# A change to a kernel

A Trainium2 kernel in Tile for eight cores. Each change is traced through the code before it is run; then its result is given, and at the end why.

## The inputs

From the reference program:

~~~python
kernel_name = 'mk_flamingo_gated_d1_seqx_r4_a3a7af'
~~~

The reference program's inputs, by name, type and shape, before any split over the cores:

~~~text
x: bfloat16 [16, 256, 256]
ctx_1024: bfloat16 [16, 256, 256]
g_xattn: bfloat16 [1]
g_ffn: bfloat16 [1]
L0_xattn_wq: bfloat16 [256, 256]
L0_xattn_wk: bfloat16 [256, 256]
L0_xattn_wv: bfloat16 [256, 256]
L0_ffn_Wg: bfloat16 [8, 256]
L0_ffn_W1: bfloat16 [8, 704, 256]
L0_ffn_W2: bfloat16 [8, 704, 256]
L0_ffn_W3: bfloat16 [8, 256, 704]
~~~

## The kernel

This version passes the check below.

~~~python
import concourse.bass as bass
from concourse import mybir
from concourse.dve_ops import TENSOR_MUL_SAT, TENSOR_SCALAR_MUL_SAT
from concourse.libnrt import ArmIdentity, fabric_of
F32 = mybir.dt.float32
BF = mybir.dt.bfloat16
FH = mybir.dt.float16
I32 = mybir.dt.int32
U32 = mybir.dt.uint32
AF = mybir.ActivationFunctionType
ALU = mybir.AluOpType
AX = mybir.AxisListType
ET = mybir.EngineType
GROUPS = [list(range(8))]
BIG = 3.0e38
def input_shard_spec():
    ax = ("core_a", "core_b", "hbm")
    return {
        "x": (ax, None, None),
        "ctx_1024": (ax, None, None),
        "L0_ffn_W1": (ax, None, None),
        "L0_ffn_W2": (ax, None, None),
        "L0_ffn_W3": (ax, None, None),
    }
def chip_arms():
    arms = {}
    for k in range(128):
        a = ArmIdentity(k, n=128)
        arms[a.logical] = a
    return arms
def kernel(tc, ins, outs):
    nc = tc.nc
    x_d, c_d = ins["x"], ins["ctx_1024"]
    w1_d, w2_d, w3_d = ins["L0_ffn_W1"], ins["L0_ffn_W2"], ins["L0_ffn_W3"]
    out_d = outs[0]
    V, A, G, T, SP = nc.vector, nc.scalar, nc.gpsimd, nc.tensor, nc.sync
    arms, fab = chip_arms(), fabric_of(None)
    def root_of(arm):
        t = arms[arm.logical - arm.logical % 8].pa
        return t, fab.reachable_engines(arm.pa.rid, arm.pa.se_id, t.rid, t.se_id)
    with tc.sbuf_pool(name="sb", bufs=1) as sb, tc.psum_pool(name="ps", bufs=1) as pp:
        def tl(name, shape, dt, **kw):
            return sb.tile(shape, dt, name=name, **kw)
        bank = [pp.tile([128, 512], F32, name=f"bank{i}") for i in range(8)]
        def bv(i, dt=F32):
            return bank[i][:] if dt == F32 else bank[i][:].bitcast(dt)
        cyc = [0, 1, 2, 3, 4, 5]
        def nxt():
            i = cyc.pop(0)
            cyc.append(i)
            return i
        with tc.manual_schedule(engines={ET.PE, ET.Activation, ET.DVE, ET.Pool}):
            wc = tl("wc", [128, 11, 256], BF, tag="r3")
            w3 = tl("w3", [128, 2, 704], BF, tag="r0")
            gx = tl("gx", [128, 2], BF)
            wg = tl("wg", [8, 256], BF)
            def warm(n, i=None):
                for _ in range(n):
                    T.matmul(bv(7)[:, 64:512] if i is None else bv(i), lhsT=zz[:, 0:128], rhs=zz[:, 0:448 if i is None else 512], start=True, stop=True)
            wqk = tl("wqk", [128, 3, 2, 256], BF, tag="r2")
            xb = tl("xb", [128, 2, 2, 256], BF)
            cb = tl("cb", [128, 2, 2, 256], BF)
            for i, nm in ((0, "L0_xattn_wq"), (1, "L0_xattn_wk")):
                (SP, A)[i].dma_start(out=wqk[:, i, :, :], in_=ins[nm][:, :].rearrange("(t p) h -> p t h", p=128))
            A.dma_start(out=cb[:].rearrange("p b j d -> p b (j d)"), in_=c_d[:, :, :].rearrange("b (p j) d -> p b (j d)", j=2))
            SP.dma_start(out=wc[:, 1:6, :], in_=w1_d[0, 0:640, :].rearrange("(p j) d -> p j d", j=5))
            A.dma_start(out=xb[:].rearrange("p b j d -> p b (j d)"), in_=x_d[:, :, :].rearrange("b (p j) d -> p b (j d)", j=2))
            SP.dma_start(out=wqk[:, 2, :, :], in_=ins["L0_xattn_wv"][:, :].rearrange("(t p) h -> p t h", p=128))
            SP.dma_start(out=wc[:, 6:11, :], in_=w2_d[0, 0:640, :].rearrange("(p j) d -> p j d", j=5))
            SP.dma_start(out=w3[:], in_=w3_d[0, :, :].rearrange("(t p) h -> p t h", p=128))
            cs, xs = [cb[:, b] for b in range(2)], [xb[:, b] for b in range(2)]
            idb = tl("idb", [128, 128], BF)
            idh = tl("idh", [128, 128], FH)
            ones = tl("ones", [128, 128], BF)
            tri = tl("tri", [128, 128], BF)
            io256 = tl("io256", [128, 256], BF)
            io512 = tl("io512", [128, 512], FH)
            io8 = tl("io8", [128, 8], F32)
            iof = tl("iof", [128, 512], F32, tag="q1")
            zz = tl("zz", [128, 512], BF)
            mh = tl("mh", [128, 4], F32)
            z8 = tl("z8", [128, 8], F32)
            ci = tl("ci", [128, 4], I32)
            wT = tl("wT", [128, 22, 128], BF)
            w3T = tl("w3T", [128, 6, 2, 128], BF)
            WT1 = tl("WT1", [128, 8, 1536], BF)
            WT2 = tl("WT2", [128, 8, 1280], BF)
            W3 = tl("W3", [128, 8, 1536], BF)
            ev = tl("ev", [128, 7, 2, 2, 256], BF)
            V.memset(zz[:], 0.0)
            V.memset(mh[:], -0.5)
            V.memset(z8[:], 0.0)
            for i, v in enumerate((1, 2, 256, 768)):
                V.memset(ci[:, i:i + 1], v)
            dum = tl("dum", [128, 2], F32)
            A.activation(out=dum[:], in_=mh[:, 0:2], func=AF.Tanh)
            G.memset(ones[:], 1.0)
            G.affine_select(out=idb[:], in_=ones[:], compare_op=ALU.is_equal, fill=0.0, base=0,
                            pattern=[[1, 128]], channel_multiplier=-1)
            G.dma_start(out=wg[:], in_=ins["L0_ffn_Wg"][:, :])
            G.dma_start(out=wc[0:64, 0, :], in_=w1_d[0, 640:704, :])
            G.dma_start(out=wc[64:128, 0, :], in_=w2_d[0, 640:704, :])
            G.memset(w3T[64:128, 5, :, :], 0.0)
            G.dma_start(out=gx[:, 0:1], in_=ins["g_xattn"][:].unsqueeze(0).broadcast_to([128, 1]))
            G.dma_start(out=gx[:, 1:2], in_=ins["g_ffn"][:].unsqueeze(0).broadcast_to([128, 1]))
            G.tensor_copy(out=idh[:], in_=idb[:])
            G.affine_select(out=tri[:], in_=ones[:], compare_op=ALU.is_ge, fill=0.0, base=0,
                            pattern=[[1, 128]], channel_multiplier=-1)
            for i in range(6):
                T.matmul(bv(i), lhsT=zz[:, 0:128], rhs=zz[:], start=True, stop=True)
            why = "a group has 256 tokens and 512 pairs"
            _, cr = nc.values_load_multi_w_load_instructions(
                ci[0:1, 0:4], engines=(ET.Activation, ET.DVE, ET.PE), min_val=1, max_val=768, skip_runtime_bounds_check_because=why)
            c1, c2, c256, c768 = cr
            gs = tl("gs", [8, 1], F32)
            wgc = tl("wgc", [8, 256], BF)
            wgf = tl("wgf", [8, 256], F32, tag="io512")
            wgh = tl("wgh", [8, 2, 256], BF)
            wgT = tl("wgT", [128, 2, 2, 8], BF)
            A.activation(out=wgc[:], in_=wg[:], func=AF.Identity, scale=-1.0 / 256, accum_out=gs[:])
            A.activation(out=wgh[:, 0, :], in_=wg[:], func=AF.Identity, bias=gs[:])
            th = tl("th", [128, 2], F32)
            G.tensor_scalar(out=wgf[:], in0=wg[:], scalar1=gs[:], scalar2=None, op0=ALU.add)
            G.tensor_tensor(out=wgh[:, 1, :], in0=wgf[:], in1=wgh[:, 0, :], op=ALU.subtract)
            wcoll = tc.collective(replica_groups=GROUPS, shared_outs=[WT1[:], WT2[:], W3[:]], sems=3, stream="w")
            wcc = wcoll.__enter__()
            def w_tr(blocks, p):
                for i, (t, j) in enumerate(blocks):
                    T.transpose(p[:, i * 128:(i + 1) * 128], wc[:, j, t * 128:(t + 1) * 128], idb[:])
            def w_out(eng, o0, n, p):
                eng(out=wT[:, o0:o0 + n, :].rearrange("p j q -> p (j q)"), in_=p[:, 0:n * 128])
            wqkT = tl("wqkT", [128, 3, 2, 256], BF, tag="r1")
            cx = [tl(f"cx{b}", [128, 2, 2, 2, 128], BF) for b in range(2)]
            def tr_qkv(i, p):
                for ht in range(2):
                    for dt in range(2):
                        T.transpose(p[:, ht * 256 + dt * 128: ht * 256 + dt * 128 + 128],
                                    wqk[:, i, dt, ht * 128:(ht + 1) * 128], idb[:])
            def tr_cx(b, w, p):
                src = (cs[b], xs[b])[w]
                for dt in range(2):
                    for j in range(2):
                        o = ((w * 2 + dt) * 2 + j) * 128
                        T.transpose(p[:, o:o + 128], src[:, j, dt * 128:(dt + 1) * 128], idb[:])
            def cx_out(b, w, p):
                A.copy(out=cx[b][:, w, :, :, :].rearrange("p t j q -> p (t j q)"), in_=p[:, w * 512:w * 512 + 512])
            for i, bk in ((1, 1), (0, 2)):
                tr_qkv(i, bv(bk, BF)[:, 0:512])
                V.tensor_copy(out=wqkT[:, i, :, :].rearrange("p a b -> p (a b)"), in_=bv(bk, BF)[:, 0:512])
            warm(1, 6)
            pm = [bv(m)[:, 0:256] for m in (4, 7)]
            for m in range(2):
                for k in range(2):
                    T.matmul(pm[m], lhsT=wqkT[:, 1, k, m * 128:(m + 1) * 128], rhs=wqkT[:, 0, k, :], start=k == 0, stop=k == 1)
            tr_cx(0, 0, bv(3, BF))
            tr_cx(1, 0, bv(0, BF))
            st = tl("st", [128, 4, 6], F32)
            mv = tl("mv", [128, 4, 2], F32)
            rs = tl("rs", [128, 4], F32)
            ms = tl("ms", [128, 2], F32)
            Mh = tl("Mh", [128, 2, 2, 256], BF, tag="q0")
            def x_stat(*qs):
                for q in qs:
                    V.bn_stats(out=st[:, q, :], in_=xs[q // 2][:, q % 2, :])
            def x_agg(b):
                for q in (b * 2, b * 2 + 1):
                    V.bn_aggr(out=mv[:, q, :], in_=st[:, q, :])
            def x_rs(b):
                r = rs[:, b * 2:b * 2 + 2]
                V.tensor_scalar(out=r, in0=mv[:, b * 2:b * 2 + 2, 1], scalar1=1e-5, scalar2=None, op0=ALU.add)
                G.tensor_tensor(out=r, in0=r, in1=mh[:, 0:2], op=ALU.pow)
            for m in range(2):
                V.tensor_reduce(out=ms[:, m:m + 1], in_=pm[m], axis=AX.X, op=ALU.add)
            V.tensor_scalar(out=ms[:], in0=ms[:], scalar1=-1.0 / 256, scalar2=None, op0=ALU.mult)
            V.tensor_copy(out=cx[0][:, 0, :, :, :].rearrange("p t j q -> p (t j q)"), in_=bv(3, BF)[:, 0:512])
            for m in range(2):
                A.activation(out=Mh[:, 0, m, :], in_=pm[m], func=AF.Identity, bias=ms[:, m:m + 1])
            for m in range(2):
                V.scalar_tensor_tensor(out=Mh[:, 1, m, :], in0=pm[m], scalar=ms[:, m:m + 1],
                                       in1=Mh[:, 0, m, :], op0=ALU.add, op1=ALU.subtract)
            for t in range(2):
                w_tr([(t, j) for j in range(1, 6)], bv(1 + t, BF))
            w_tr([(0, 0), (1, 0)], bv(6, BF)[:, 768:1024])
            w_out(A.copy, 7, 5, bv(2, BF))
            for dt in range(2):
                for j in range(2):
                    T.transpose(bv(5, BF)[:, (dt * 2 + j) * 128:(dt * 2 + j) * 128 + 128], xs[0][:, j, dt * 128:(dt + 1) * 128], idb[:])
            w_out(V.tensor_copy, 2, 5, bv(1, BF))
            V.tensor_copy(out=cx[0][:, 1, :, :, :].rearrange("p t j q -> p (t j q)"), in_=bv(5, BF)[:, 0:512])
            cx_out(1, 0, bv(0, BF))
            w_out(A.copy, 0, 2, bv(6, BF)[:, 768:1024])
            tr_qkv(2, bv(6, BF)[:, 0:512])
            for hl in range(2):
                for dt in range(2):
                    T.transpose(bv(6, BF)[:, 512 + (hl * 2 + dt) * 8:512 + (hl * 2 + dt) * 8 + 8], wgh[:, hl, dt * 128:(dt + 1) * 128], idb[0:8, 0:8])
            x_stat(0, 1)
            winc1 = wcc.remote_dma_broadcast_einops(
                WT1[:], wT[:, 0:12, :].rearrange("p j q -> p (j q)"), remote_sem=wcc.sems[0], repeat="R p f -> S p R f")
            GW = [tl(f"GW{b}", [128, 2, 2, 256], BF) for b in range(2)]
            vv = [tl(f"vv{b}", [128, 2, 256], FH) for b in range(2)]
            Pt = [tl(f"P{b}", [128, 2, 256], FH) for b in range(2)]
            nb = [tl(f"nb{b}", [128, 2], F32) for b in range(2)]
            sm = [tl(f"sm{b}", [128, 2], F32) for b in range(2)]
            wu = tl("wu", [128, 2, 16], BF)
            vw = [tl(f"vw{b}", [128, 2, 2, 8], FH) for b in range(2)]
            pGv = [bv(i).rearrange("p (m d) -> p m d", m=2) for i in (3, 0)]
            pv = [bv(4 + b) for b in range(2)]
            plv = [[bv(1)[:, 0:256], bv(2)[:, 0:256]], [bv(0)[:, 0:256], bv(1)[:, 0:256]]]
            pu = bv(6)[:, 128:144]
            def gw_mm(b):
                for m in range(2):
                    n = 0
                    for hl in range(2):
                        for k in range(2):
                            T.matmul(pGv[b][:, m, :], lhsT=Mh[:, hl, k, m * 128:(m + 1) * 128],
                                     rhs=cx[b][:, 0, k, :, :].rearrange("p j q -> p (j q)"), start=n == 0, stop=n == 3)
                            n += 1
            def gw_hi(b):
                A.copy(out=GW[b][:, 0, :, :], in_=pGv[b])
            def gw_lo(b):
                V.tensor_tensor(out=GW[b][:, 1, :, :], in0=pGv[b], in1=GW[b][:, 0, :, :], op=ALU.subtract)
            def logits(b, hl):
                for j in range(2):
                    for k in range(2):
                        T.matmul(plv[b][j], lhsT=cx[b][:, 1, k, j, :], rhs=GW[b][:, hl, k, :], start=hl + k == 0, stop=hl + k == 2)
            def s_red(b, j):
                V.tensor_reduce(out=nb[b][:, j:j + 1], in_=plv[b][j], axis=AX.X, op=ALU.max)
            def s_exp(b, j):
                V.scalar_tensor_tensor(out=nb[b][:, j:j + 1], in0=nb[b][:, j:j + 1], scalar=-1.0,
                                       in1=rs[:, b * 2 + j:b * 2 + j + 1], op0=ALU.mult, op1=ALU.mult)
                A.activation(out=Pt[b][:, j, :], in_=plv[b][j], func=AF.Exp, bias=nb[b][:, j:j + 1],
                             scale=rs[:, b * 2 + j:b * 2 + j + 1], accum_out=sm[b][:, j:j + 1])
            def vw_evac(b):
                ps = bv(6 + b)
                V.tensor_copy(out=vw[b][:, 0, :, :].rearrange("p j e -> p (j e)"), in_=ps[:, 0:16])
                V.tensor_tensor(out=vw[b][:, 1, :, :].rearrange("p j e -> p (j e)"), in0=ps[:, 0:16],
                                in1=vw[b][:, 0, :, :].rearrange("p j e -> p (j e)"), op=ALU.subtract)
            def pv_mm(b):
                for j in range(2):
                    for k in range(2):
                        T.matmul(pv[b][:, j * 256:(j + 1) * 256], lhsT=cx[b][:, 0, k, j, :], rhs=wqk[:, 2, k, :], start=k == 0, stop=k == 1)
            def vv_out(b):
                A.copy(out=vv[b][:].rearrange("p j d -> p (j d)"), in_=pv[b])
            def vw_mm(b):
                ps = bv(6 + b)
                for j in range(2):
                    n = 0
                    for k in range(2):
                        for hl in range(2):
                            T.matmul(ps[:, j * 8:j * 8 + 8], lhsT=cx[b][:, 0, k, j, :], rhs=wu[:, hl, k * 8:k * 8 + 8], start=n == 0, stop=n == 3)
                            n += 1
            gw_mm(0)
            gw_hi(0)
            A.copy(out=wqkT[:, 2, :, :].rearrange("p a b -> p (a b)"), in_=bv(6, BF)[:, 0:512])
            tr_cx(1, 1, bv(7, BF))
            gw_mm(1)
            gw_hi(1)
            gw_lo(0)
            V.tensor_copy(out=wgT[:].rearrange("p a b c -> p (a b c)"), in_=bv(6, BF)[:, 512:544])
            x_agg(0)
            x_rs(0)
            x_stat(2)
            logits(0, 0)
            logits(0, 1)
            s_red(0, 0)
            s_red(0, 1)
            G.iota(iof[:], pattern=[[1, 512]], base=1, channel_multiplier=0,
                   allow_small_or_imprecise_dtypes=True)
            G.tensor_scalar(out=io8[:], in0=iof[:, 0:8], scalar1=-1.0, scalar2=None, op0=ALU.add)
            G.tensor_copy(out=io256[:], in_=iof[:, 0:256])
            G.tensor_copy(out=io512[:], in_=iof[:])
            cx_out(1, 1, bv(7, BF))
            A.activation(out=th[:], in_=gx[:], func=AF.Tanh)
            s_exp(0, 0)
            s_exp(0, 1)
            for m in range(2):
                n = 0
                for k in range(2):
                    for hl in range(2):
                        T.matmul(pu[:, m * 8:m * 8 + 8], lhsT=wqkT[:, 2, k, m * 128:(m + 1) * 128], rhs=wgT[:, hl, k, :],
                                 start=n == 0, stop=n == 3)
                        n += 1
            V.tensor_copy(out=wu[:, 0, :], in_=pu)
            V.tensor_tensor(out=wu[:, 1, :], in0=pu, in1=wu[:, 0, :], op=ALU.subtract)
            w_tr([(0, j) for j in range(6, 11)], bv(3, BF))
            w_out(A.copy, 12, 5, bv(3, BF))
            pv_mm(0)
            vw_mm(0)
            w_tr([(1, j) for j in range(6, 11)], bv(7, BF))
            gw_lo(1)
            logits(1, 0)
            logits(1, 1)
            w3p, w3q = bv(5, BF), bv(0, BF)[:, 0:512]
            def w3_tr(js):
                for j in js:
                    for dt in range(2):
                        o = (j * 2 + dt) * 128
                        if j < 4:
                            T.transpose(w3p[:, o:o + 128], w3[:, dt, 0:640].rearrange("p (q j) -> p j q", j=5)[:, j, :], idb[:])
                        elif j == 4:
                            T.transpose(w3q[:, o - 1024:o - 896], w3[:, dt, 0:640].rearrange("p (q j) -> p j q", j=5)[:, j, :], idb[:])
                        else:
                            T.transpose(w3q[0:64, o - 1024:o - 896], w3[:, dt, 640:704], idb[:])
            def w3_out(a, n, eng):
                if a < 4:
                    eng(out=w3T[:, a:a + n, :, :].rearrange("p j t q -> p (j t q)"), in_=w3p[:, a * 256:(a + n) * 256])
                else:
                    eng(out=w3T[:, 4, :, :].rearrange("p t q -> p (t q)"), in_=w3q[:, 0:256])
                    eng(out=w3T[0:64, 5, :, :].rearrange("p t q -> p (t q)"), in_=w3q[0:64, 256:512])
            def w3_send():
                wi = wcc.remote_dma_broadcast_einops(
                    W3[:], w3T[:].rearrange("p j t q -> p (j t q)"), remote_sem=wcc.sems[2], repeat="R p f -> S p R f")
                wcc.wait_inc(wcc.sems[0], winc1, acquire=[WT1[:]])
                wcc.wait_inc(wcc.sems[1], winc2, acquire=[WT2[:]])
                wcc.wait_inc(wcc.sems[2], wi, acquire=[W3[:]])
                wcoll.__exit__(None, None, None)
            PT = [tl(f"PT{b}", [128, 2, 2, 128], FH) for b in range(2)]
            x1 = [tl(f"x1_{b}", [128, 2, 256], F32) for b in range(2)]
            xtb = [tl(f"xtb{b}", [128, 2, 256], BF) for b in range(2)]
            S = [tl(f"S{b}", [128, 2, 8, 256], BF) for b in range(2)]
            rank = [tl(f"rank{b}", [128, 24], F32) for b in range(2)]
            oh = [tl(f"oh{b}", [128, 2, 2, 8], BF) for b in range(2)]
            wts = [tl(f"wts{b}", [128, 2, 2], F32) for b in range(2)]
            po_ = [None, None]
            mx8 = [tl(f"mx8{b}", [128, 2, 8], F32) for b in range(2)]
            ix8 = [tl(f"ix8{b}", [128, 2, 8], U32) for b in range(2)]
            msk = [tl(f"msk{b}", [128, 2, 8], BF) for b in range(2)]
            posm = [tl(f"posm{b}", [128, 2, 8], F32) for b in range(2)]
            st2 = [tl(f"st2{b}", [128, 2, 6], F32) for b in range(2)]
            mv2 = [tl(f"mv2{b}", [128, 2, 2], F32) for b in range(2)]
            rs2 = [tl(f"rs2{b}", [128, 2], F32) for b in range(2)]
            nbm = [tl(f"nbm{b}", [128, 2], F32) for b in range(2)]
            nbi = [tl(f"nbi{b}", [128, 2, 8], I32) for b in range(2)]
            bas = [tl(f"bas{b}", [128, 8], F32) for b in range(2)]
            def st_scale(b, j):
                V.reciprocal(out=sm[b][:, j:j + 1], in_=sm[b][:, j:j + 1])
                V.tensor_scalar(out=Pt[b][:, j, :], in0=Pt[b][:, j, :], scalar1=sm[b][:, j:j + 1], scalar2=th[:, 0:1],
                                op0=ALU.mult, op1=ALU.mult)
            pPT = [[bv(2, FH)[:, 0:256], bv(5, FH)[:, 256:512]], [bv(2, FH)[:, 0:256], bv(2, FH)[:, 256:512]]]
            def st_tr(b, j):
                for kt in range(2):
                    T.transpose(pPT[b][j][:, kt * 128:kt * 128 + 128], Pt[b][:, j, kt * 128:(kt + 1) * 128], idh[:])
            def st_pt(b, j, eng):
                eng(out=PT[b][:, j, :, :].rearrange("p a c -> p (a c)"), in_=pPT[b][j])
            def st_pv(b):
                po_[b] = [bv((4, 5)[b])[:, 0:256], bv((3, 5)[b])[:, 256:512]]
                ps = bv(6 + b)
                for j in range(2):
                    o = ps[:, 16 + j * 8:24 + j * 8]
                    n = 0
                    for k in range(2):
                        for hl in range(2):
                            T.matmul(o, lhsT=cx[b][:, 1, k, j, :], rhs=wgT[:, hl, k, :], start=n == 0, stop=False)
                            n += 1
                    for kt in range(2):
                        for hl in range(2):
                            n += 1
                            T.matmul(o, lhsT=PT[b][:, j, kt, :], rhs=vw[b][:, hl, kt, :], start=False, stop=n == 8)
            def st_pvo(b):
                po = po_[b]
                for j in range(2):
                    T.matmul(po[j], lhsT=idb[:], rhs=xs[b][:, j, :], start=True, stop=False)
                    for kt in range(2):
                        T.matmul(po[j], lhsT=PT[b][:, j, kt, :], rhs=vv[b][:, kt, :], start=False, stop=kt == 1)
            def st_top(b):
                ps = bv(6 + b)
                for j in range(2):
                    V.max(out=mx8[b][:, j, :], in_=ps[:, 16 + j * 8:24 + j * 8])
                for j in range(2):
                    V.max_index(out=ix8[b][:, j, :], in_max=mx8[b][:, j, :], in_values=ps[:, 16 + j * 8:24 + j * 8])
            def st_oh(b):
                V.tensor_tensor(out=oh[b][:], in0=io8[:].unsqueeze(1).unsqueeze(1).broadcast_to([128, 2, 2, 8]),
                                in1=ix8[b][:, :, 0:2].unsqueeze(3).broadcast_to([128, 2, 2, 8]), op=ALU.is_equal)
                V.tensor_tensor(out=msk[b][:], in0=oh[b][:, :, 0, :], in1=oh[b][:, :, 1, :], op=ALU.add)
            def st_rank(b):
                ps = bv(6 + b)
                T.matmul(ps[:, 32:40], lhsT=tri[:], rhs=msk[b][:, 0, :], start=True, stop=True)
                T.matmul(ps[:, 40:48], lhsT=tri[:], rhs=msk[b][:, 1, :], start=True, stop=False)
                T.matmul(ps[:, 40:48], lhsT=ones[:], rhs=msk[b][:, 0, :], start=False, stop=True)
                for j in range(2):
                    T.matmul(ps[:, 48:56], lhsT=ones[:], rhs=msk[b][:, j, :], start=j == 0, stop=j == 1)
            def st_stat(b):
                for j in range(2):
                    V.bn_stats(out=st2[b][:, j, :], in_=po_[b][j])
            def st_agg(b):
                for j in range(2):
                    V.bn_aggr(out=mv2[b][:, j, :], in_=st2[b][:, j, :])
                V.tensor_scalar(out=rs2[b][:], in0=mv2[b][:, :, 1], scalar1=1e-5, scalar2=None, op0=ALU.add)
                G.tensor_tensor(out=rs2[b][:], in0=rs2[b][:], in1=mh[:, 0:2], op=ALU.pow)
            def st_pos(b):
                ps = bv(6 + b)
                V.tensor_tensor(out=posm[b][:], in0=ps[:, 32:48].rearrange("p (j e) -> p j e", j=2), in1=msk[b][:], op=ALU.mult)
                V.tensor_scalar(out=nbi[b][:, 0, :], in0=ps[:, 48:56], scalar1=1.0, scalar2=None, op0=ALU.max)
            def st_rcopy(b):
                A.copy(out=rank[b][:], in_=bv(6 + b)[:, 32:56])
            def st_nbm(b):
                V.scalar_tensor_tensor(out=nbm[b][:], in0=mv2[b][:, :, 0], scalar=-1.0, in1=rs2[b][:], op0=ALU.mult, op1=ALU.mult)
            def st_xtb(b, js=(0, 1)):
                for j in js:
                    if b == 1 or j == 0:
                        V.tensor_scalar(out=xtb[b][:, j, :], in0=po_[b][j], scalar1=rs2[b][:, j:j + 1], scalar2=nbm[b][:, j:j + 1],
                                        op0=ALU.mult, op1=ALU.add)
                        continue
                    A.activation(out=xtb[b][:, j, :], in_=po_[b][j], func=AF.Identity, bias=nbm[b][:, j:j + 1], scale=rs2[b][:, j:j + 1])
            def st_x1(b):
                if b == 0:
                    for j in range(2):
                        A.copy(out=x1[b][:, j, :], in_=po_[b][j])
                else:
                    A.copy(out=x1[b][:].rearrange("p j d -> p (j d)"), in_=bv(5))
            def st_bas(b):
                cnt = rank[b][:, 16:24]
                V.tensor_tensor_scan(out=bas[b][:], data0=cnt, data1=z8[:], initial=0.0, op0=ALU.add, op1=ALU.add)
                V.tensor_tensor(out=bas[b][:], in0=bas[b][:], in1=cnt, op=ALU.subtract)
                V.tensor_copy(out=nbi[b][:, 1, :], in_=bas[b][:])
                V.scalar_tensor_tensor(out=wts[b][:], in0=mx8[b][:, :, 0:2], scalar=th[:, 1:2],
                                       in1=rs2[b][:].unsqueeze(2).broadcast_to([128, 2, 2]), op0=ALU.mult, op1=ALU.mult)
            def st_S(b, eng, es):
                for e in es:
                    for j in range(2):
                        eng.tensor_scalar(out=S[b][:, j, e, :], in0=io256[:], scalar1=posm[b][:, j, e:e + 1], scalar2=None, op0=ALU.is_equal)
            def load_regs(b, row, engines, lo, hi):
                r = []
                for i in range(2):
                    _, q = nc.values_load_multi_w_load_instructions(
                        nbi[b][0:1, row, i * 4:i * 4 + 4], engines=engines, min_val=lo, max_val=hi, skip_runtime_bounds_check_because=why)
                    r += list(q)
                return r
            def set_shapes(b, en):
                n = load_regs(b, 0, (en.engine,), 1, 256)
                for i in (0, 4):
                    if en is T:
                        T.move_shape([T.shape_register(b * 8 + i + q) for q in range(4)],
                                     [[(c1, n[i + q]), (c1, c1), (c1, c1), (c1, c1)] for q in range(4)])
                    else:
                        en.move_shape([en.shape_register(b * 16 + i + q) for q in range(4)],
                                      [[(c1, n[i + q]), (c256, c2), (c1, c1), (c1, c1)] for q in range(4)])
                        en.move_shape([en.shape_register(b * 16 + 8 + i + q) for q in range(4)],
                                      [[(c1, n[i + q]), (c768, c2), (c1, c1), (c1, c1)] for q in range(4)])
            hp = [tl(f"h{e}", [128, 6, 3, 256], BF, tag=f"r{e}") for e in range(5)]
            hs = [hp[e // 3][:, :, e % 3, :] for e in range(15)]
            yT = [tl(f"yT{b}", [128, 2, 768], BF, tag=f"GW{b}") for b in range(2)]
            Sw = []
            swT = [tl(f"swT{b}", [128, 4, 2, 128], BF, tag=f"q{b}") for b in range(2)]
            yv = [None, None]
            pos = [tl(f"pos{b}", [128, 2, 2], F32) for b in range(2)]
            tmp = tl("tmp", [128, 2, 2, 8], F32)
            xgs = {}
            def gather(g, e, bk=None, full=False):
                Rn = T.shape_register(g * 8 + e)
                p = bv(nxt() if bk is None else bk).rearrange("p (t n) -> p t n", t=2)
                for dt in range(2):
                    for j in range(2):
                        T.matmul(p[:, dt, :].shape_from_register(Rn), lhsT=xtb[g][:, j, dt * 128:(dt + 1) * 128],
                                 rhs=S[g][:, j, e, :].shape_from_register(Rn), start=j == 0, stop=j == 1)
                xg = tl("xg", [128, 2, 256], BF, tag="xg", bufs=12)
                R = A.shape_register(g * 16 + e)
                if full:
                    A.copy(out=xg[:], in_=p)
                else:
                    A.activation(out=xg[:].shape_from_register(R), in_=p.shape_from_register(R), func=AF.Copy)
                xgs[g, e] = xg
            def ffn_m(g, e, up):
                Rn = T.shape_register(g * 8 + e)
                xg = xgs[g, e]
                h = hs[(g * 8 + e) % 15]
                for pr in range(3):
                    p = bv(nxt()).rearrange("p (q n) -> p q n", q=2)
                    for q in range(2):
                        i = pr * 2 + q
                        for k in range(2):
                            if i == 5:
                                lw = WT1[:, e, k * 128 + 64 * up:k * 128 + 64 * up + 128]
                            elif up:
                                lw = WT2[:, e, (k * 5 + i) * 128:(k * 5 + i + 1) * 128]
                            else:
                                lw = WT1[:, e, (2 + k * 5 + i) * 128:(3 + k * 5 + i) * 128]
                            T.matmul(p[:, q, :].shape_from_register(Rn), lhsT=lw, rhs=xg[:, k, :].shape_from_register(Rn), start=k == 0, stop=k == 1)
                    hv = h[:, pr * 2:pr * 2 + 2, 0:256]
                    if up:
                        R2 = V.shape_register(g * 16 + 8 + e)
                        V.custom_op(TENSOR_MUL_SAT, out=hv.shape_from_register(R2), in0=p.shape_from_register(V.shape_register(g * 16 + e)),
                                    in1=hv.shape_from_register(R2), s0=BIG, s1=-BIG)
                    else:
                        A.activation(out=hv.shape_from_register(A.shape_register(g * 16 + 8 + e)),
                                     in_=p.shape_from_register(A.shape_register(g * 16 + e)), func=AF.Silu)
            def gate(g, e):
                ffn_m(g, e, 0)
            def up(g, e):
                ffn_m(g, e, 1)
            ysem = tc.alloc_semaphore("ysem")
            def ffn_b(g, es, base):
                for e in es:
                    Rn = T.shape_register(g * 8 + e)
                    Wv = W3[:, e, :].rearrange("p (j t q) -> p j t q", t=2, q=128)
                    i = nxt()
                    p = bv(i).rearrange("p (t n) -> p t n", t=2)
                    for dt in range(2):
                        for blk in range(6):
                            T.matmul(p[:, dt, :].shape_from_register(Rn), lhsT=Wv[:, blk, dt, :],
                                     rhs=hs[(g * 8 + e) % 15][:, blk, 0:256].shape_from_register(Rn), start=blk == 0, stop=blk == 5)
                    with tc.tile_critical(name="y_out", done={(ysem, 1): [bank[i], yT[g]]}):
                        V.custom_op(TENSOR_SCALAR_MUL_SAT, out=yT[g][:, :, bass.ds(base[e], 256)].shape_from_register(V.shape_register(g * 16 + 8 + e)),
                                    in0=p.shape_from_register(V.shape_register(g * 16 + e)),
                                    s0=1.0, s1=1.0, imm2=BIG).then_inc(ysem, 1)
            def sw_pos(g):
                t = rank[g][:, 0:16].rearrange("p (j e) -> p j e", j=2)
                G.tensor_tensor(out=t, in0=t, in1=bas[g][:].unsqueeze(1).broadcast_to([128, 2, 8]), op=ALU.add)
                G.tensor_tensor(out=tmp[:], in0=t.unsqueeze(2).broadcast_to([128, 2, 2, 8]), in1=oh[g][:], op=ALU.mult)
                for w in (4, 2):
                    G.tensor_tensor(out=tmp[:, :, :, 0:w], in0=tmp[:, :, :, 0:w], in1=tmp[:, :, :, w:2 * w], op=ALU.add)
                G.tensor_tensor(out=pos[g][:].unsqueeze(3), in0=tmp[:, :, :, 0:1], in1=tmp[:, :, :, 1:2], op=ALU.add)
            def sw_build(g, j):
                if not Sw:
                    t = tl("Sw", [128, 2, 2, 2, 512], BF, tag="S0")
                    Sw.extend(t[:, q] for q in range(2))
                for k in range(2):
                    V.tensor_scalar(out=Sw[g][:, k, j, :], in0=io512[:], scalar1=pos[g][:, j, k:k + 1], scalar2=wts[g][:, j, k:k + 1],
                                    op0=ALU.is_equal, op1=ALU.mult)
                G.tensor_tensor(out=Sw[g][:, 0, j, :], in0=Sw[g][:, 0, j, :], in1=Sw[g][:, 1, j, :], op=ALU.add)
            def sw_tr(g, engs):
                for hf in range(2):
                    p = bv(nxt(), BF)[:, 0:512]
                    for j in range(2):
                        for s in range(2):
                            c = (s * 2 + j) * 128
                            T.transpose(p[:, c:c + 128], Sw[g][:, 0, j, (hf * 2 + s) * 128:(hf * 2 + s + 1) * 128], idb[:])
                    engs[hf](out=swT[g][:, hf * 2:hf * 2 + 2, :, :].rearrange("p a b c -> p (a b c)"), in_=p)
            def y_tr(g):
                yv[g] = tl(f"yv{g}", [128, 4, 256], BF, tag=("cb", "cx0")[g])
                for s in range(4):
                    p = bv(nxt(), BF)[:, 0:256]
                    for dt in range(2):
                        T.transpose(p[:, dt * 128:(dt + 1) * 128], yT[g][:, dt, s * 128:(s + 1) * 128], idb[:])
                    (V.tensor_copy if s % 2 == 0 else A.copy)(out=yv[g][:, s, :], in_=p)
            def combine(g, j):
                po = bv(nxt())[:, 0:256]
                for s in range(4):
                    T.matmul(po, lhsT=swT[g][:, s, j, :], rhs=yv[g][:, s, :], start=s == 0, stop=s == 3)
                res = tl(f"res{g}_{j}", [128, 256], BF, tag=("P0", "P1", "vv0", "vv1")[g * 2 + j])
                V.tensor_tensor(out=res[:], in0=po, in1=x1[g][:, j, :], op=ALU.add)
                return res
            ov = out_d[:, :, :].rearrange("(r b) (p j) d -> b j p r d", b=2, j=2)
            def send(g, pieces):
                res = [combine(g, j) for j in range(2)]
                for arm in tc.SwitchCoreId([ET.Pool], n=128):
                    r = arm.logical % 8
                    if r == 0:
                        cc.wait_entry_barrier(synchronizes=[ev[:]])
                        tot = sum(bin(root_of(arms[arm.logical + q])[1]).count("1") for q in range(1, 8))
                        for j, p0, p1, sem in pieces:
                            cc.wait_inc(cc.sems[sem], tot, acquire=[ev[p0:p1, :, g, j, :]])
                        continue
                    t, m = root_of(arm)
                    for j, p0, p1, sem in pieces:
                        cc.remote_dma(ev[p0:p1, r - 1, g, j, :], res[j][p0:p1, :], remote_sem=cc.sems[sem],
                                      pid=t.pnc, routing_id=t.rid, dma_engine_mask=m)
                for j in range(2):
                    A.dma_start(out=ov[g, j][:, 0, :], in_=res[j][:])
                for j, p0, p1, sem in pieces:
                    SP.dma_start(out=ov[g, j][p0:p1, 1:8], in_=ev[p0:p1, :, g, j, :])
            vv_out(0)
            st_scale(0, 0)
            st_scale(0, 1)
            st_tr(0, 0)
            st_pt(0, 0, A.copy)
            st_tr(0, 1)
            st_pt(0, 1, A.copy)
            vw_evac(0)
            s_red(1, 0)
            s_red(1, 1)
            x_stat(3)
            x_agg(1)
            x_rs(1)
            st_pv(0)
            st_pvo(0)
            pv_mm(1)
            vv_out(1)
            w_out(A.copy, 17, 5, bv(7, BF))
            winc2 = wcc.remote_dma_broadcast_einops(
                WT2[:], wT[:, 12:22, :].rearrange("p j q -> p (j q)"), remote_sem=wcc.sems[1], repeat="R p f -> S p R f")
            st_top(0)
            st_oh(0)
            s_exp(1, 0)
            s_exp(1, 1)
            st_rank(0)
            w3_tr(range(0, 6))
            st_stat(0)
            st_agg(0)
            st_pos(0)
            warm(6, 1)
            st_S(0, V, (0,))
            set_shapes(0, T)
            set_shapes(0, A)
            st_S(0, G, (5,))
            st_nbm(0)
            st_xtb(0)
            A.activation(out=dum[:], in_=th[:], func=AF.Silu)
            gather(0, 0, 1)
            st_S(0, V, (1,))
            w3_out(0, 2, V.tensor_copy)
            w3_out(2, 2, V.tensor_copy)
            w3_out(4, 2, A.copy)
            st_scale(1, 0)
            st_scale(1, 1)
            vw_mm(1)
            st_S(0, V, (2,))
            st_x1(0)
            st_rcopy(0)
            gather(0, 1, 5)
            st_tr(1, 0)
            st_tr(1, 1)
            V.tensor_copy(out=PT[1][:].rearrange("p j a c -> p (j a c)"), in_=bv(2, FH)[:, 0:512])
            vw_evac(1)
            w3_send()
            st_S(0, G, (6,))
            cyc[:] = [0, 6, 4, 3, 1]
            gate(0, 0)
            gather(0, 2)
            gate(0, 1)
            st_pv(1)
            st_S(0, V, (3, 4, 7))
            st_top(1)
            cyc.append(2)
            gather(0, 3)
            st_pvo(1)
            gate(0, 2)
            st_oh(1)
            st_stat(1)
            st_agg(1)
            gate(0, 3)
            st_rank(1)
            gather(0, 4)
            st_pos(1)
            st_rcopy(1)
            cyc.append(7)
            st_bas(0)
            st_nbm(1)
            st_xtb(1)
            gather(0, 5)
            gate(0, 4)
            st_S(1, V, (0, 1))
            st_S(1, G, (3, 4, 5, 6, 7))
            set_shapes(0, V)
            gather(0, 6)
            set_shapes(1, T)
            gate(0, 5)
            st_S(1, V, (2,))
            st_bas(1)
            gather(0, 7)
            set_shapes(1, A)
            gate(0, 6)
            gather(1, 0)
            gate(0, 7)
            up(0, 0)
            gather(1, 1)
            gate(1, 0)
            st_x1(1)
            cyc.append(5)
            up(0, 1)
            sw_pos(0)
            sw_pos(1)
            G.memset(ev[:].rearrange("p a b c d -> p (a b c d)").bitcast(F32), 0.0)
            up(0, 2)
            gate(1, 1)
            gather(1, 2)
            up(0, 3)
            gate(1, 2)
            up(0, 4)
            gather(1, 3)
            up(0, 5)
            set_shapes(1, V)
            gate(1, 3)
            up(0, 6)
            up(0, 7)
            up(1, 0)
            gather(1, 4)
            up(1, 1)
            up(1, 2)
            up(1, 3)
            base = load_regs(0, 1, (ET.DVE,), 0, 512)
            ffn_b(0, (0, 1), base)
            ffn_b(0, (2, 3), base)
            sw_build(0, 0)
            gate(1, 4)
            gather(1, 5)
            ffn_b(0, (4, 5), base)
            sw_build(0, 1)
            gate(1, 5)
            gather(1, 6)
            ffn_b(0, (6, 7), base)
            up(1, 4)
            with tc.collective(replica_groups=GROUPS, shared_outs=[ev[:]], sems=4, stream="o") as cc:
                gate(1, 6)
                gather(1, 7)
                y_tr(0)
                sw_build(1, 0)
                up(1, 5)
                sw_tr(0, (A.copy, A.copy))
                up(1, 6)
                sw_build(1, 1)
                gate(1, 7)
                send(0, ((0, 0, 128, 0), (1, 0, 128, 1)))
                base = load_regs(1, 1, (ET.DVE,), 0, 512)
                up(1, 7)
                ffn_b(1, (0, 1, 2, 3), base)
                sw_tr(1, (A.copy, A.copy))
                ffn_b(1, (4, 5, 6, 7), base)
                warm(2, nxt())
                y_tr(1)
                send(1, ((0, 0, 128, 2), (1, 0, 128, 3)))
~~~

## The check

Each version is built for the chip and then run in the instruction-level simulator with its race detector on. The run must end, and the outputs must be finite and agree with the reference within bounds. A version can fail by a data race, a semaphore race, a deadlock, NaN or inf, wrong values, a read of memory that it has not written, or a refusal by the build. The simulator fills memory that was never written with NaN and refuses most reads of bytes that still belong to an earlier tile. Tile gives a tile its slot at its first write; tiles of one tag take their slots in the order in which the code first writes them, while other ready work may be reordered; a deadlock over slots is found when the kernel is built. The race detector takes semaphore waits and drains, with what follows from them, as order. Queue order serves between TensorE's matmuls and transposes, except in the row-tile case below; on another engine it does not order a compute instruction's write after an earlier compute instruction's read, whatever the distance. It also counts as data races, when nothing orders them, two engines on one PSUM bank and 32-partition quadrant, reads included; two matmuls from different row tiles of one tiling mode into one bank and quadrant; and two Pool instructions in which different Q7 cores both read or both write the same 16 partitions, the cores being counted from each operand's start partition. A wait on an engine's compute instruction covers its earlier compute instructions. Most reads of SBUF or PSUM bytes last written under another tensor's name are refused, padding included.

## Change 1, to the kernel above

~~~diff
--- before.py
+++ after.py
@@ -181,6 +181,10 @@
             for t in range(2):
                 w_tr([(t, j) for j in range(1, 6)], bv(1 + t, BF))
             w_tr([(0, 0), (1, 0)], bv(6, BF)[:, 768:1024])
+            tr_qkv(2, bv(6, BF)[:, 0:512])
+            for hl in range(2):
+                for dt in range(2):
+                    T.transpose(bv(6, BF)[:, 512 + (hl * 2 + dt) * 8:512 + (hl * 2 + dt) * 8 + 8], wgh[:, hl, dt * 128:(dt + 1) * 128], idb[0:8, 0:8])
             w_out(A.copy, 7, 5, bv(2, BF))
             for dt in range(2):
                 for j in range(2):
@@ -189,10 +193,6 @@
             V.tensor_copy(out=cx[0][:, 1, :, :, :].rearrange("p t j q -> p (t j q)"), in_=bv(5, BF)[:, 0:512])
             cx_out(1, 0, bv(0, BF))
             w_out(A.copy, 0, 2, bv(6, BF)[:, 768:1024])
-            tr_qkv(2, bv(6, BF)[:, 0:512])
-            for hl in range(2):
-                for dt in range(2):
-                    T.transpose(bv(6, BF)[:, 512 + (hl * 2 + dt) * 8:512 + (hl * 2 + dt) * 8 + 8], wgh[:, hl, dt * 128:(dt + 1) * 128], idb[0:8, 0:8])
             x_stat(0, 1)
             winc1 = wcc.remote_dma_broadcast_einops(
                 WT1[:], wT[:, 0:12, :].rearrange("p j q -> p (j q)"), remote_sem=wcc.sems[0], repeat="R p f -> S p R f")
@@ -290,7 +290,7 @@
             gw_lo(1)
             logits(1, 0)
             logits(1, 1)
-            w3p, w3q = bv(5, BF), bv(0, BF)[:, 0:512]
+            w3p, w3q = bv(2, BF), bv(0, BF)[:, 0:512]
             def w3_tr(js):
                 for j in js:
                     for dt in range(2):
@@ -567,23 +567,25 @@
             st_tr(0, 1)
             st_pt(0, 1, A.copy)
             vw_evac(0)
-            s_red(1, 0)
-            s_red(1, 1)
             x_stat(3)
             x_agg(1)
             x_rs(1)
+            s_red(1, 0)
+            s_red(1, 1)
             st_pv(0)
+            pv_mm(1)
             st_pvo(0)
-            pv_mm(1)
-            vv_out(1)
             w_out(A.copy, 17, 5, bv(7, BF))
             winc2 = wcc.remote_dma_broadcast_einops(
                 WT2[:], wT[:, 12:22, :].rearrange("p j q -> p (j q)"), remote_sem=wcc.sems[1], repeat="R p f -> S p R f")
             st_top(0)
-            st_oh(0)
             s_exp(1, 0)
             s_exp(1, 1)
+            st_oh(0)
+            A.activation(out=dum[:], in_=th[:], func=AF.Silu)
+            vv_out(1)
             st_rank(0)
+            vw_mm(1)
             w3_tr(range(0, 6))
             st_stat(0)
             st_agg(0)
@@ -595,27 +597,24 @@
             st_S(0, G, (5,))
             st_nbm(0)
             st_xtb(0)
-            A.activation(out=dum[:], in_=th[:], func=AF.Silu)
+            st_x1(0)
             gather(0, 0, 1)
-            st_S(0, V, (1,))
+            st_S(0, V, (1, 2))
+            gather(0, 1, 5)
+            st_scale(1, 0)
+            st_scale(1, 1)
+            st_rcopy(0)
             w3_out(0, 2, V.tensor_copy)
             w3_out(2, 2, V.tensor_copy)
-            w3_out(4, 2, A.copy)
-            st_scale(1, 0)
-            st_scale(1, 1)
-            vw_mm(1)
-            st_S(0, V, (2,))
-            st_x1(0)
-            st_rcopy(0)
-            gather(0, 1, 5)
+            w3_out(4, 2, V.tensor_copy)
+            st_S(0, G, (6,))
+            cyc[:] = [0, 6, 4, 3, 1]
+            gate(0, 0)
             st_tr(1, 0)
             st_tr(1, 1)
             V.tensor_copy(out=PT[1][:].rearrange("p j a c -> p (j a c)"), in_=bv(2, FH)[:, 0:512])
             vw_evac(1)
             w3_send()
-            st_S(0, G, (6,))
-            cyc[:] = [0, 6, 4, 3, 1]
-            gate(0, 0)
             gather(0, 2)
             gate(0, 1)
             st_pv(1)
~~~

### Trace

1. The diff, hunk by hunk.
 - Hunk 1: `tr_qkv(2, ...)` and the four `wgh` transposes (bank 6, BF columns 0:512 and 512:544) move above `w_out(A.copy, 7, 5, ...)`.
 - Hunk 2: `w3p` goes from bank 5 to bank 2; `w3q` stays in bank 0.
 - Hunk 3: `s_red(1, *)` moves below `x_rs(1)`, and `pv_mm(1)` above `st_pvo(0)`. `vv_out(1)`, `st_oh(0)` and the `dum` Silu move after or near `s_exp(1, *)`. `vw_mm(1)` moves up before `w3_tr`.
 - Hunk 4: `st_x1(0)`, `gather(0, 1, 5)`, `st_scale(1, *)`, `st_rcopy(0)` and the `w3_out` calls are reordered, with the last `w3_out` now on V. `cyc[:] = ...` and `gate(0, 0)` move above `st_tr(1, *)`, `vw_evac(1)` and `w3_send()`.

2. Hunk 1: does bank 6 lose the `w_tr` result at BF 768:1024 (bytes 1536 to 2047)? The moved transposes write bytes 0 to 1023 and 1024 to 1087. The Trainium skill's PSUM page says `first_mm` clears bits over the bank but not data, so the result survives until `w_out(A.copy, 0, 2, ...)`. `wgh`, `wqk` and `idb` are all written above. The bytes stay disjoint.

3. Bank 2 as `w3p`: columns j*256 for j = 0 to 3 cover 0:1024, the whole bank. Earlier tenants are `plv[0][1]`, read by `s_exp(0, 1)`, and `pPT[0][0]`, read by `st_pt(0, 0, A.copy)`; both reads precede `w3_tr`. The next tenant is `st_tr(1, *)`, now after `w3_out(0, 2)` and `w3_out(2, 2)`. Bank 2 enters `cyc` only after `st_top(1)`.

4. Bank 0 as `w3q`: `plv[1][0]` is last read by `s_exp(1, 0)`, before `w3_tr`. `w3_out(4, 2, V.tensor_copy)` reads BF 0:256 and 256:512 before `gate(0, 0)` takes bank 0. V reading PSUM into a BF tile in SBUF is legal.

5. Bank 5: `pPT[0][1]` is read by `st_pt(0, 1, A.copy)`, then `pv_mm(1)` fills the bank, and `vv_out(1)` reads it before `gather(0, 1, 5)`. `st_pvo(0)` uses bank 4 columns 0:256 and bank 3 columns 256:512, so the swap with `pv_mm(1)` touches different banks.

6. Bank 7: `vw_mm(1)` writes fp32 columns 0:16. `w_out(A.copy, 17, 5, bv(7, BF))` has already read BF 0:640, and bank 7 is not in `cyc` yet. `vw_evac(1)` still precedes `st_pv(1)`.

7. `gate(0, 0)` takes banks 0, 6 and 4. Bank 6 columns 32:56 were read by `st_pos(0)` and `st_rcopy(0)`. Bank 4 was read by `st_stat(0)`, `st_xtb(0)` and `st_x1(0)`. `xgs[0, 0]` exists from `gather(0, 0, 1)`. The PSUM side has its readers first.

8. What are the weight operands of `gate(0, 0)`? In `ffn_m` with up = 0, i = 0, k = 0 gives `WT1[:, 0, 256:384]`; i = 4, k = 1 gives `WT1[:, 0, 1408:1536]`; i = 5 gives `WT1[:, 0, 0:128]` and `[128:256]`. Every one of the 12 matmuls reads WT1.

9. Who writes WT1? Only `wcc.remote_dma_broadcast_einops(WT1[:], wT[:, 0:12, :] ...)`, run on each of eight cores, with completion counted on `wcc.sems[0]`. WT1 is in `shared_outs`. Which line orders arrival against a local read? Only `wcc.wait_inc(wcc.sems[0], winc1, acquire=[WT1[:]])`, inside `w3_send()`. Before the change `w3_send()` preceded `gate(0, 0)`; now it follows it.

10. Could another wait cover it? The gate's other waits concern `xg`, banks and shape registers, all local. The slice `[:, 0, ...]` is expert 0's, sent by one core of the group, so on the other seven cores it comes from a remote engine. A local dependency on this core's own broadcast instruction says nothing about a peer's write. The DMA page of the Trainium skill puts a transfer's landing at its full completion semaphore, and that semaphore is not waited on here before the read. PE runs in written order under `manual_schedule`, so the 12 matmuls stand ahead of anything the later wait releases.

11. Remaining places: `gate(0, 1)` and `gather(0, 2)` stay after `w3_send()`. `s_red(1)` after `x_rs(1)` and the earlier `dum` Silu touch no new bytes. `st_S(0, V, (1, 2))` precedes both of its gathers.

12. Weighing: the PSUM moves close. The fault is the read of WT1 by `gate(0, 0)` ahead of its acquire: nothing orders the peers' writes and the PE reads. The broadcast was issued far earlier, so the bytes may already be there, yet the pair remains unordered on every schedule. Bytes still unwritten at that moment would instead be NaN; whether the builder itself checks for an acquire is not visible in the printed lines. The forecast is a data race on WT1.

Verdict before the run: it fails with a data race (chance of passing: 4 in 100).

### Result

The version failed with a data race.

~~~text
concourse.bass_interp.WorkerRaceCondition: Worker process crashed during simulation: 1 (exit code 1), 2 (exit code 1), 3 (exit code 1), 4 (exit code 1), 5 (exit code 1), 6 (exit code 1), 7 (exit code 1), 8 (exit code 1)
Worker 1 raised bass_rust.RaceCondition: Multi-core race on WT1_139: prior op issued by core 0, current op issued by core 0 (detected on core 0)
READ(WT1_139) without proper synchronization with prior op WRITE(WT1_139) that updates collective_0_88 to 2, but this READ only waited on collective_0_88 >= 0.
Prior Instruction I-262 :  PL RemoteDMABroadcastHostgenTriggerAnt wait:S[monotonic_255]>=R[Pool_monotonic_255_cnt] out=[dt.bfloat16@WT1_139_set:[[12288, 128], [1, 12288]]] in=[dt.bfloat16@wT_137_set:[[2816, 128], [1, 1536]]] contiguous_bytes=3072 remote_sem=101 remote_sem_name=collective_0_88 local_sem_update=SyncUpdate(sync_type='semaphore', id=133, ant_name='DMAHOSTGEN1_88', update_mode='sem-add-imm', update_value=16, update_reg=None) src_stride_d=0 src_stride_i=262144 src_stride_j=0 dst_stride_s=3072 dst_stride_i=262144 dst_stride_j=0 dim_i=128 dim_j=1 dst_shared=False cce=0 cce_dtype=0 rep [cut]
Current Instruction I-2688 :  PE Ldweights wait:S[DMAHOSTGEN1_88]>=16 in=[dt.bfloat16@WT1_139_set+256:[[12288, 128], [1, 128]]] tile_size=(128, 128) tile_position=(0, 0)  layer=timed_kernel
Prior Instruction Traceback:
File "kernel.py", line 197, in kernel
winc1 = wcc.remote_dma_broadcast_einops(
Current Instruction Traceback:
File "kernel.py", line 612, in tile_own_6e8fd98
~~~

## Trying a fix

Steps 8 to 10 found it: Ldweights I-2688 reads `WT1` at +256, the i = 0, k = 0 block, after local DMAHOSTGEN1_88 >= 16 but collective_0_88 >= 0. Broadcast I-262 adds 2 there. The acquire in `w3_send()` must precede `gate(0, 0)`; moving that call keeps the gate early.

~~~diff
--- before.py
+++ after.py
@@ -608,4 +608,5 @@
             w3_out(2, 2, V.tensor_copy)
             w3_out(4, 2, V.tensor_copy)
+            w3_send()
             st_S(0, G, (6,))
             cyc[:] = [0, 6, 4, 3, 1]
@@ -615,5 +616,4 @@
             V.tensor_copy(out=PT[1][:].rearrange("p j a c -> p (j a c)"), in_=bv(2, FH)[:, 0:512])
             vw_evac(1)
-            w3_send()
             gather(0, 2)
             gate(0, 1)
~~~

The `WT1` acquire is declared before its first reader, so all 12 matmuls of `gate(0, 0)` wait for the peers' pushes. `winc2` and all three `w3_out` calls already precede the new place, so `w3T` is filled and no send depends on the gate. No space is added. The remaining risk is a second fault in the reordered PSUM work, which the race could have hidden; the recounted bank tenants look closed. Chance of passing: 88 in 100.

The patched version passed the check.

The run confirms the patch: with the acquire declared before `gate(0, 0)` no race is reported. It cures the fault. The patched version was not run on a chip. The gate stays ahead of `st_tr(1, *)`; the send now also stands before `st_S(0, G, (6,))`, `st_tr(1, *)` and `vw_evac(1)`, which the edit had ahead of it. Declaring only the `winc1` wait ahead of the gate would be another way, not tried here. No moved hunk was tested alone.

## Why change 1 failed

The deciding rule comes from the tools' source: `wait_inc`, as called here, executes nothing and holds no engine; it declares a count, and this core's later reads and writes of the buffers in `acquire=` wait for it, while its earlier ones do not. Before the change `w3_send()` stood above `gate(0, 0)`, which protected these reads. On a chip the harm is real though not run: any of the eight cores could load expert 0's weights before they land.

The trace in hindsight. The forecast was right. Steps 9 and 10 decided it. The message names core 0's own write as the prior operation, where the trace spoke of peers' writes; both lack the same wait. Step 10's list of the gate's other waits leaves out the one that the message prints, local `DMAHOSTGEN1_88` >= 16, though its next remark on this core's own broadcast covers it.

Step 1 is false in its numbering: "Hunk 2: `w3p` goes from bank 5 to bank 2" is the third of five printed hunks, and the trace lists four. The doubt in step 12 about a builder check is settled: the kernel built and the simulation's detector objected. The patched version passes with the PSUM moves kept, which supports steps 2 to 7.

To carry over. When a read or a write of a buffer that a remote transfer fills moves earlier, check that it still stands after the `wait_inc` whose `acquire=` names that buffer, because the declaration orders only later accesses; a helper such as `w3_send()` can hide that call.
